# A change to a kernel

A Trainium2 kernel in raw Bass. Each change is traced through the code before it is run; then its result is given, and at the end why.

## The inputs

From the reference program:

~~~python
kernel_name = 'mk_conv_seq_d1_conv_nchw128_1b53e5'
~~~

The reference program's inputs, by name, type and shape:

~~~text
x: float32 [16, 128, 64, 64]
L0_conv_fc1_w: float32 [256, 128]
L0_conv_fc1_b: float32 [256]
L0_conv_dw_w: float32 [256, 1, 3, 3]
L0_conv_dw_b: float32 [256]
L0_conv_in_proj_w: float32 [512, 256]
L0_conv_in_proj_b: float32 [512]
L0_conv_x_proj_w: float32 [2, 48, 256]
L0_conv_dt_proj_w: float32 [2, 256, 16]
L0_conv_dt_proj_b: float32 [2, 256]
L0_conv_A_log: float32 [2, 256, 16]
L0_conv_Ds: float32 [2, 256]
L0_conv_out_norm_w: float32 [256]
L0_conv_out_norm_b: float32 [256]
L0_conv_out_proj_w: float32 [256, 256]
L0_conv_out_proj_b: float32 [256]
L0_conv_norm_w: float32 [256]
L0_conv_norm_b: float32 [256]
L0_conv_fc2_w: float32 [128, 256]
L0_conv_fc2_b: float32 [128]
~~~

## The kernel

This version passes the check below. Parts that the changes do not touch are left out, as marked.

~~~python
from contextlib import ExitStack
import numpy as np
import concourse.bass as bass
from concourse import mybir
ALU = mybir.AluOpType
ACT = mybir.ActivationFunctionType
F32 = mybir.dt.float32
BF16 = mybir.dt.bfloat16
IMAGES, DIM, H, W = 16, 128, 64, 64
P = 128
INNER, STATES, RANK, DIRS = 256, 16, 16, 2
HALVES = INNER // P
TOKENS = H * W
WIN = 512
WINS = TOKENS // WIN
BLOCKS = WIN // P
HALF = WIN // 2
PRES = TOKENS // HALF
ROWS = HALF // W
# ... lines 20 to 30 stand in the diff
class Step:
    def __init__(self, b, k, w, parity, first_image, last_image):
        self.b, self.k, self.w, self.parity = b, k, w, parity
        self.s = b * STEPS + k * WINS + w
        self.static_w = w if isinstance(w, int) else None
        w0 = self.static_w
        self.first = first_image and k == 0 and w0 == 0
        self.last = last_image and k == 1 and w0 == WINS - 1
        self.pre = not last_image
        self.pre_index = (b + 1) * PRES + k * WINS + w
# ... lines 41 to 50 left out
        self.keep_y0 = self.left == 0
        self.keep_window = WINS - 1 if (k == 1 and w0 == 0) else w - 1
# ... lines 53 to 66 left out
        self.post1_before = (k == 1 and (w0 is None or w0 >= 2)) or (k == 0 and w0 in (0, 1) and not first_image)
        self.p1_before = self.p2
# ... lines 69 to 84 left out
def blocks_of(window):
    if isinstance(window, int):
        return slice(window * BLOCKS, (window + 1) * BLOCKS)
    return bass.ds(window * BLOCKS, BLOCKS)
def wait(engine, sem, value):
    if isinstance(value, int) and value <= 0:
        return
    engine.wait_ge(sem, value)
def build(nc, d):
    ctx = ExitStack()
    with ctx:
        def sb(name, shape, dt=F32):
            return ctx.enter_context(nc.sbuf_tensor(name, shape, dt))
        def ps(name, shape):
            return ctx.enter_context(nc.psum_tensor(name, shape, F32))
        def sem(name):
# ... lines 101 to 111 stand in the diff
        in_b = sb("in_b", [1, 2 * INNER])
        ones = sb("ones", [1, HALF])
        low_w = sb("low_w", [P, HALVES, LOW])
        dt_w = sb("dt_w", [LOW, INNER])
        dt_b = sb("dt_b", [P, HALVES])
        A = sb("A", [P, DIRS, HALVES, STATES])
        D = sb("D", [P, DIRS, HALVES])
        D_sum = sb("D_sum", [P, HALVES])
# ... lines 120 to 123 left out
        out_w = sb("out_w", [P, HALVES, INNER])
        out_b = sb("out_b", [1, INNER])
# ... lines 126 to 130 left out
        hidden = sb("hidden", [P, HALVES, HALF])
        xi_out = sb("xi_out", [P, HALVES, HALF])
        z_out = sb("z_out", [P, HALVES, HALF])
        xi = [sb(f"xi{i}", [P, HALVES, WIN]) for i in range(2)]
        dt = [sb(f"dt{i}", [P, HALVES, WIN]) for i in range(2)]
        dtx = [sb(f"dtx{i}", [P, HALVES, WIN]) for i in range(2)]
# ... lines 137 to 151 stand in the diff
        gated = sb("gated", [P, HALVES, WIN])
        z_in = sb("z_in", [P, HALVES, WIN])
        o = sb("o", [P, BLOCKS, INNER])
        o_t = sb("o_t", [P, HALVES, WIN])
        x_in = sb("x_in", [P, WIN])
# ... lines 157 to 172 stand in the diff
        s_const = sem("constants_loaded")
        s_setup_dve = sem("setup_vector")
        s_setup_act = sem("setup_scalar")
        s_setup_pe = sem("setup_tensor")
        s_halo = sem("halo_loaded")
        s_xi_in = sem("xi_window_loaded")
        s_z_in = sem("z_window_loaded")
        s_x_in = sem("x_window_loaded")
        s_xi_st = sem("xi_stored")
# ... lines 182 to 189 stand in the diff
        s_h1 = sem("h1_ready")
        s_h = sem("h_ready")
        s_carry = sem("carry_saved")
        s_hc = sem("hc_ready")
        s_y = sem("y_added")
        s_skip = sem("skip_ready")
        s_skip_y = sem("skip_added")
        s_y0 = sem("y0_saved")
# ... lines 198 to 205 stand in the diff
        s_lin = sem("dt_linear_copied")
        s_cap = sem("dt_capped")
        s_e = sem("dt_exp_ready")
        s_ln = sem("dt_log_ready")
        s_dt = sem("dt_ready")
        s_dtx = sem("dtx_ready")
        s_conv = sem("conv_ready")
        s_hid = sem("hidden_ready")
        s_xip = sem("xi_projected")
        s_zp = sem("z_projected")
        s_xia = sem("xi_ready")
        s_za = sem("z_ready")
        s_stat = [sem("norm1_stats"), sem("norm2_stats")]
# ... lines 219 to 224 stand in the diff
        s_gz = sem("gated_ready")
        s_op = sem("out_projected")
        s_o = sem("out_projection_copied")
        s_t2 = sem("norm2_transposed")
        s_ot = sem("norm2_transposed_copied")
        s_fc2 = sem("fc2_ready")
        s_res = sem("result_ready")
# ... lines 232 to 238 stand in the diff
            (edge_scale, d["edge_scale"]),
            (in_w[:, :, :], d["in_w_t"].rearrange("(a p) n -> p a n", p=P)),
            (in_b[:, :], d["in_b"]),
            (A[:, :, :, :], d["A_log"].rearrange("p (k a n) -> p k a n", k=DIRS, a=HALVES)),
            (D[:, :, :], d["Ds"].rearrange("p (k a) -> p k a", k=DIRS)),
# ... lines 244 to 255 left out
        def _(sp):
# ... lines 257 to 282 left out
            def store_pre(q, b, hw):
# ... lines 284 to 288 left out
                wait(sp, s_za, q + 1)
                sp.dma_start(z_to, z_out[:, :, :]).then_inc(s_z_st, 16)
            def load_window(s1, b, k, win, par, skips=0):
                src = xi_dram[b, :, :, win * WIN:(win + 1) * WIN]
                stored = 16 * (b * PRES + 2 * win + 2)
                ahead(skips, stored, s1 - 1, 2 * s1, src)
                wait(sp, s_skip, skips)
                wait(sp, s_xi_st, stored)
                wait(sp, s_dtx, s1 - 1)
                wait(sp, s_low, s1 - 1)
# ... lines 299 to 305 stand in the diff
                stored = 16 * (b * PRES + 2 * win + 2)
                ahead(p, stored, src)
                wait(sp, s_gz, p)
                wait(sp, s_z_st, stored)
                sp.dma_start(z_in[:, :, :], src).then_inc(s_z_in, 16)
            def load_x(p, b, win):
                src = x_flat[b, :, win * WIN:(win + 1) * WIN]
                ahead(p, src)
                wait(sp, s_res, p)
                sp.dma_start(x_in[:, :], src).then_inc(s_x_in, 16)
# ... lines 316 to 367 left out
        def _(pe):
            mm = nc.tensor.matmul
            def turn(out, in_, start):
                return mm(out, in_, ident[:, :], is_transpose=True, start=start, stop=True, skip_group_check=True)
            pe.wait_ge(s_const, 16 * len(constants))
            for a in range(HALVES):
                last = mm(post_bank[:, 0:1], fc2_w[:, a, :], norm2_b[:, a:a + 1], start=(a == 0), stop=(a == HALVES - 1))
            last.then_inc(s_setup_pe, 1)
            def conv(q, lo, hi):
                for i in range(lo, hi):
                    a, tap = divmod(i, TAPS + 1)
                    out = pre_bank[:, a * HALF:(a + 1) * HALF]
                    if tap < TAPS:
                        dy, dx = divmod(tap, 3)
                        last = mm(out, conv_w[:, tap, a * P:(a + 1) * P], x_halo[:, dy:dy + ROWS, dx:dx + W],
                                  start=(tap == 0), stop=False)
                    else:
# ... lines 385 to 410 stand in the diff
                if n == 0:
                    if left == 0:
                        pe.wait_ge(s_y0, st.kept_before + 1)
                    elif left == 1:
# ... lines 415 to 421 stand in the diff
                pe.wait_ge(s_skip, count)
                for a in range(HALVES):
                    for j in range(BLOCKS):
                        last = turn(y_bank[:, j, a * P:(a + 1) * P], skip[:, a, j * P:(j + 1) * P], start=False)
                last.then_inc(s_skip_y, 1)
            def turn1(p, a):
                if a == 0:
                    pe.wait_ge(s_norm[0], p + 1)
                else:
                    pe.wait_ge(s_g, 2 * p + 1)
# ... lines 432 to 449 stand in the diff
                else:
                    pe.wait_ge(s_ot, 2 * p + 1)
                for j in range(BLOCKS):
                    last = turn(post_bank[:, j * P:(j + 1) * P], o[:, j, a * P:(a + 1) * P], start=True)
                last.then_inc(s_t2, 1)
            def fc2(p):
                pe.wait_ge(s_ot, 2 * p + 2)
                for c in range(HALVES):
# ... lines 458 to 478 stand in the diff
                s, par, nxt = st.s, st.parity, 1 - st.parity
# ... lines 480 to 523 stand in the diff
                    if st.post1:
                        if n == 10:
                            if st.post2:
                                pe.wait_ge(s_res, st.p2 + 1)
# ... lines 528 to 551 stand in the diff
        @block.scalar
        def _(act):
            run = nc.scalar.activation
            nc.scalar.preload_act_table_set(LN_EXP_SET)
# ... lines 556 to 561 stand in the diff
            def silu_xi_z(q):
                act.wait_ge(s_xip, q + 1)
                wait(act, s_xi_st, 16 * q)
                run(xi_out[:, :, :], pre_bank[:, :].rearrange("p (a n) -> p a n", a=HALVES), ACT.Silu).then_inc(s_xia, 1)
# ... lines 566 to 579 stand in the diff
                    wait(act, s_dt, s1)
                run(dt_lin[:, a, :], pre_bank[:, :], ACT.Identity, bias=dt_b[:, a:a + 1]).then_inc(s_lin, 1)
            def dt_softplus(s1):
                act.wait_ge(s_cap, s1 + 1)
                run(dt_exp[:, :, :], dt_exp[:, :, :], ACT.Exp).then_inc(s_e, 1)
                act.wait_ge(s_e, s1 + 1)
                run(dt_exp[:, :, :], dt_exp[:, :, :], ACT.Ln, bias=1.0).then_inc(s_ln, 1)
            def decays(st, n):
# ... lines 588 to 591 left out
                for a in range(HALVES):
                    last = run(decay[:, n % RING, a, :], dt[st.parity][:, a, :], ACT.Exp, scale=A[:, st.k, a, n:n + 1])
                last.then_inc(s_decay, 1)
            def affine1(p, a):
                act.wait_ge(s_t1, 2 * p + a + 1)
                run(gated[:, a, :], post_bank[:, :], ACT.Identity, bias=norm1_b[:, a:a + 1],
                    scale=norm1_w[:, a:a + 1]).then_inc(s_g, 1)
            def copy_o(p, a):
                act.wait_ge(s_op, 2 * p + a + 1)
                nc.scalar.copy(o[:, 2 * a:2 * a + 2, :], post_bank[:, :].rearrange("p (j n) -> p j n", j=2)).then_inc(s_o, 1)
            def copy_ot(p, a):
                act.wait_ge(s_t2, 2 * p + a + 1)
# ... lines 604 to 609 stand in the diff
            with act.Fori(1, PRES) as q:
                silu_hidden(q)
# ... lines 612 to 686 stand in the diff
        def _(dve):
            V = nc.vector
            dve.wait_ge(s_const, 16 * len(constants))
            V.memset(x_halo[:, :, :], 0.0).then_inc(s_setup_dve, 1)
            V.memset(ones[:, :], 1.0).then_inc(s_setup_dve, 1)
            V.memset(minus_half[:, :], -0.5).then_inc(s_setup_dve, 1)
            V.tensor_tensor(conv_w[:, :, :], dw_all, fc1_t.rearrange("p (t n) -> p t n", t=1).broadcast_to((P, TAPS, INNER)),
                            ALU.mult).then_inc(s_setup_dve, 1)
            V.tensor_tensor(edge_w[:, :], edge_w[:, :], edge_scale, ALU.mult).then_inc(s_setup_dve, 1)
            V.tensor_tensor(D_sum[:, :], D[:, 0, :], D[:, 1, :], ALU.add).then_inc(s_setup_dve, 1)
            dve.wait_ge(s_setup_act, 1)
            V.tensor_scalar(A[:, :, :, :], A[:, :, :, :], -1.0, None, ALU.mult).then_inc(s_setup_dve, 1)
            dve.wait_ge(s_setup_pe, 1)
            V.tensor_tensor(fc2_b[:, :], post_bank[:, 0:1], fc2_b_in, ALU.add).then_inc(s_setup_dve, 1)
            V.tensor_tensor(fc2_w[:, :, :], fc2_w[:, :, :],
# ... lines 702 to 725 stand in the diff
                dve.wait_ge(s_stat[i], BLOCKS * (p + 1))
                V.memset(var_eps[i][:, :], EPS).then_inc(s_ve[i], 1)
                for j in range(BLOCKS):
                    V.bn_aggr(moments[i][:, j, :], stats[i][:, j, :]).then_inc(s_mom[i], 1)
# ... lines 730 to 741 stand in the diff
                wait(dve, s_t1, 2 * p)
                dve.wait_ge(s_y0, p + 1)
                V.tensor_tensor(yt[:, :, :], y_bank[:, :, :], y0[:, blocks_of(window), :],
                                ALU.add).then_inc(s_yt, 1)
                dve.wait_ge(s_yt, p + 1)
            def finish_out(p):
                dve.wait_ge(s_fc2, p + 1)
                dve.wait_ge(s_x_in, 16 * (p + 1))
# ... lines 750 to 820 stand in the diff
            G = nc.gpsimd
            def inverse_root(i, p):
                pool.wait_ge(s_ve[i], 2 * p + 2)
                G.tensor_tensor(rstd[i][:, :], var_eps[i][:, :], minus_half[:, :], ALU.pow).then_inc(s_rstd[i], 1)
            def gate(p):
# ... lines 826 to 847 stand in the diff
            inverse_root(1, end - 2)
            gate(end - 1)
            inverse_root(1, end - 1)
def edge_table():
    inside = np.ones((PRES, TAPS + 1, ROWS, W), np.float32)
    for tap in range(TAPS):
# ... lines 854 to 859 left out
            inside[:, tap, :, 0] = 0
        if dx == 2:
# ... lines 862 to 888 stand in the diff
        "dw_rep": np.broadcast_to(get["dw_w"].reshape(INNER, TAPS).T.reshape(1, TAPS * INNER), (P, TAPS * INNER)),
        "edge_w": np.concatenate([get["dw_w"].reshape(INNER, TAPS).T, get["dw_b"].reshape(1, INNER)]),
# ... lines 891 to 897 stand in the diff
        "Ds": get["Ds"].reshape(DIRS, HALVES, P).transpose(2, 0, 1).reshape(P, -1),
        "norm1_w": get["out_norm_w"].reshape(HALVES, P).T,
        "norm1_b": get["out_norm_b"].reshape(HALVES, P).T,
        "norm2_w": get["norm_w"].reshape(HALVES, P).T,
        "norm2_b": get["norm_b"].reshape(HALVES, P).T,
# ... lines 903 to 917 left out
~~~

## The check

Each version is built for the chip and then run in the instruction-level simulator with its race detector on. The run must end, and the outputs must be finite and agree with the reference within bounds. A version can fail by a data race, a semaphore race, a deadlock, NaN or inf, wrong values, a read of memory that it has not written, or a refusal by the build. The simulator fills memory that was never written with NaN and refuses most reads of bytes that still belong to an earlier tile.

## Change 1, to the kernel above

~~~diff
--- before.py
+++ after.py
@@ -20,11 +20,14 @@
 STEPS = DIRS * WINS
 TAPS = 9
 PARTS = 3
-SPREAD = PARTS * 2 * STATES
-LOW = SPREAD + RANK
+SPREAD = PARTS * STATES
+C_AT, DT_AT = 64, 96
+LOW = DT_AT + RANK
 EPS = 1e-6
 RING = 4
-LAG = 2
+LAG = 3
+C_PAIRS = 4
+C_RING = 2 * C_PAIRS
 EXP_CAP = 40.0
 LN_EXP_SET = "natural_log_exp_and_others"
 SILU_SET = "silu_and_others"
@@ -101,11 +104,12 @@
             return ctx.enter_context(nc.semaphore(name))
         x_flat = d["x"].rearrange("b c h w -> b c (h w)")
         out_flat = d["out"].rearrange("b c h w -> b c (h w)")
+        c_dram = nc.dram_tensor("c_scratch", (2, STATES, WIN), F32, kind="Internal").ap()
         xi_dram = nc.dram_tensor("xi_scratch", (IMAGES, P, HALVES, TOKENS), F32, kind="Internal").ap()
         z_dram = nc.dram_tensor("z_scratch", (IMAGES, P, HALVES, TOKENS), F32, kind="Internal").ap()
         ident = sb("ident", [P, P])
-        select = sb("select", [SPREAD, 2 * STATES, P], BF16)
-        part_weight = sb("part_weight", [SPREAD, 2])
+        select = sb("select", [SPREAD, STATES, P], BF16)
+        minus = sb("minus", [SPREAD, 2, LOW], BF16)
         conv_w = sb("conv_w", [P, TAPS, INNER])
         edge_w = sb("edge_w", [TAPS + 1, INNER])
         in_w = sb("in_w", [P, HALVES, 2 * INNER])
@@ -137,15 +141,14 @@
         parts = [sb(f"parts{i}", [SPREAD, WIN], BF16) for i in range(2)]
         part_high = sb("part_high", [SPREAD, WIN], BF16)
         part_mid = sb("part_mid", [SPREAD, WIN], BF16)
-        part_rest = sb("part_rest", [SPREAD, WIN])
-        low_dt = sb("low_dt", [LOW, WIN])
+        low_rows = sb("low_rows", [LOW, WIN])
         dt_lin = sb("dt_lin", [P, HALVES, WIN])
         dt_exp = sb("dt_exp", [P, HALVES, WIN])
         skip = sb("skip", [P, HALVES, WIN])
         decay = sb("decay", [P, RING, HALVES, WIN])
-        c_rows = sb("c_rows", [P, RING, WIN])
+        c_rows = sb("c_rows", [P, C_RING, WIN])
         h = sb("h", [P, RING, HALVES, WIN])
-        hc = sb("hc", [P, 2, HALVES, WIN])
+        hc = sb("hc", [P, RING, HALVES, WIN])
         carry = sb("carry", [P, STATES, HALVES])
         y0 = sb("y0", [P, TOKENS // P, INNER])
         yt = sb("yt", [P, BLOCKS, INNER])
@@ -157,16 +160,17 @@
         result = sb("result", [P, WIN])
         stats = [sb(f"stats{i}", [P, BLOCKS, 6]) for i in range(2)]
         moments = [sb(f"moments{i}", [P, BLOCKS, 2]) for i in range(2)]
+        shift = [sb(f"shift{i}", [P, BLOCKS]) for i in range(2)]
         var_eps = [sb(f"var_eps{i}", [P, BLOCKS]) for i in range(2)]
         rstd = [sb(f"rstd{i}", [P, BLOCKS]) for i in range(2)]
-        select_f32 = y0[0:SPREAD, 0:2 * STATES, 0:P]
+        select_f32 = y0[0:SPREAD, 0:STATES, 0:P]
+        minus_f32 = y0[0:SPREAD, STATES:STATES + 2, 0:LOW]
         dw_all = h[:, :, :, :].rearrange("p a b c -> p (a b c)")[:, 0:TAPS * INNER].rearrange("p (a b) -> p a b", a=TAPS)
         fc1_t = decay[:, 0, 0, 0:INNER]
         edge_scale = decay[0:TAPS + 1, 1, 0, 0:INNER]
         fc2_b_in = c_rows[:, 0, 0:1]
         b_bank = [ps(f"b_bank{i}", [P, WIN]) for i in range(2)]
-        u_bank = ps("u_bank", [P, WIN])
-        c_bank = ps("c_bank", [P, WIN])
+        u_bank = [ps(f"u_bank{a}", [P, WIN]) for a in range(HALVES)]
         y_bank = ps("y_bank", [P, BLOCKS, INNER])
         post_bank = ps("post_bank", [P, WIN])
         pre_bank = ps("pre_bank", [P, WIN])
@@ -182,8 +186,8 @@
         s_z_st = sem("z_stored")
         s_out_st = sem("output_stored")
         s_b = sem("b_broadcast")
-        s_c = sem("c_broadcast")
-        s_cc = sem("c_copied")
+        s_cst = sem("c_stored")
+        s_c = [sem(f"c_pair{i}_loaded") for i in range(C_PAIRS)]
         s_decay = sem("decay_ready")
         s_u1 = sem("u1_ready")
         s_u0 = sem("u0_ready")
@@ -198,8 +202,8 @@
         s_yt = sem("y_total_ready")
         s_low = sem("low_ranks_ready")
         s_high = sem("part_high_ready")
-        s_lowdt = sem("low_dt_copied")
-        s_rest = sem("part_rest_ready")
+        s_lowr = sem("low_rows_copied")
+        s_sub = sem("part_subtracted")
         s_mid = sem("part_mid_ready")
         s_parts = sem("parts_ready")
         s_dtp = sem("dt_projected")
@@ -219,6 +223,7 @@
         s_mom = [sem("norm1_moments"), sem("norm2_moments")]
         s_ve = [sem("norm1_var_eps"), sem("norm2_var_eps")]
         s_rstd = [sem("norm1_rstd"), sem("norm2_rstd")]
+        s_shift = [sem("norm1_shift"), sem("norm2_shift")]
         s_norm = [sem("norm1_done"), sem("norm2_done")]
         s_t1 = sem("norm1_transposed")
         s_g = sem("norm1_affine_done")
@@ -232,7 +237,7 @@
         constants = [
             (ident[:, :], d["ident"]),
             (select_f32, d["select"].rearrange("r (j p) -> r j p", p=P)),
-            (part_weight[:, :], d["part_weight"]),
+            (minus_f32, d["minus"].rearrange("r (i m) -> r i m", m=LOW)),
             (dw_all, d["dw_rep"].rearrange("p (t n) -> p t n", t=TAPS)),
             (fc1_t, d["fc1_t"]),
             (edge_w[:, :], d["edge_w"]),
@@ -299,7 +304,7 @@
                 wait(sp, s_lin, 2 * s1)
                 sp.dma_start(xi[par][:, :, :], src).then_inc(s_xi_in, 16)
                 sp.dma_start(low_w[:, :, :], d["low_w"][k].rearrange("(a p) n -> p a n", p=P)).then_inc(s_xi_in, 16)
-                sp.dma_start(dt_w[SPREAD:LOW, :], d["dt_w_t"][k]).then_inc(s_xi_in, 16)
+                sp.dma_start(dt_w[DT_AT:LOW, :], d["dt_w_t"][k]).then_inc(s_xi_in, 16)
                 sp.dma_start(dt_b[:, :], d["dt_b"][k]).then_inc(s_xi_in, 16)
             def load_z(p, b, win):
                 src = z_dram[b, :, :, win * WIN:(win + 1) * WIN]
@@ -385,26 +390,34 @@
                         last = mm(out, edge_w[:, a * P:(a + 1) * P], edge_rows[:, :], start=False, stop=True)
                 if hi == HALVES * (TAPS + 1):
                     last.then_inc(s_conv, 1)
-            def in_proj(bank, base, done):
-                for a in range(HALVES):
-                    out = bank[:, a * HALF:(a + 1) * HALF]
-                    cols = slice(base + a * P, base + (a + 1) * P)
-                    for c in range(HALVES):
-                        mm(out, in_w[:, c, cols], hidden[:, c, :], start=(c == 0), stop=False)
-                    last = mm(out, in_b[:, cols], ones[:, :], start=False, stop=True)
-                last.then_inc(done, 1)
+            def in_proj(bank, base, a, done):
+                out = bank[:, a * HALF:(a + 1) * HALF]
+                cols = slice(base + a * P, base + (a + 1) * P)
+                for c in range(HALVES):
+                    mm(out, in_w[:, c, cols], hidden[:, c, :], start=(c == 0), stop=False)
+                last = mm(out, in_b[:, cols], ones[:, :], start=False, stop=True)
+                if a == HALVES - 1:
+                    last.then_inc(done, 1)
             def low_ranks(s1, par):
                 pe.wait_ge(s_xi_in, 64 * (s1 + 1))
                 for c in range(HALVES):
                     last = mm(pre_bank[0:LOW, :], low_w[:, c, :], xi[par][:, c, :], start=(c == 0), stop=(c == HALVES - 1))
                 last.then_inc(s_low, 1)
+            def subtract(s1, i):
+                if i == 0:
+                    pe.wait_ge(s_lowr, s1 + 1)
+                    pe.wait_ge(s_high, s1 + 1)
+                else:
+                    pe.wait_ge(s_mid, s1 + 1)
+                part = part_high if i == 0 else part_mid
+                mm(pre_bank[0:LOW, :], minus[:, i, :], part[:, :], start=False, stop=True,
+                   skip_group_check=True).then_inc(s_sub, 1)
             def dt_proj(s1, a):
                 if a == 0:
-                    pe.wait_ge(s_lowdt, s1 + 1)
-                    pe.wait_ge(s_rest, s1 + 1)
+                    pe.wait_ge(s_parts, s1 + 1)
                 else:
                     pe.wait_ge(s_lin, 2 * s1 + 1)
-                mm(pre_bank[:, :], dt_w[SPREAD:LOW, a * P:(a + 1) * P], low_dt[SPREAD:LOW, :],
+                mm(pre_bank[:, :], dt_w[DT_AT:LOW, a * P:(a + 1) * P], low_rows[DT_AT:LOW, :],
                    start=True, stop=True).then_inc(s_dtp, 1)
             def add_y(s, n, left, st):
                 pe.wait_ge(s_hc, s * STATES + n + 1)
@@ -415,7 +428,7 @@
                         pe.wait_ge(s_yt, st.p1 + 1)
                 for a in range(HALVES):
                     for j in range(BLOCKS):
-                        last = turn(y_bank[:, j, a * P:(a + 1) * P], hc[:, n % 2, a, j * P:(j + 1) * P],
+                        last = turn(y_bank[:, j, a * P:(a + 1) * P], hc[:, n % RING, a, j * P:(j + 1) * P],
                                     start=(n == 0 and a == 0 and j % 2 == 0))
                 last.then_inc(s_y, 1)
             def add_skip(count):
@@ -432,18 +445,19 @@
                 for j in range(BLOCKS):
                     last = turn(post_bank[:, j * P:(j + 1) * P], yt[:, j, a * P:(a + 1) * P], start=True)
                 last.then_inc(s_t1, 1)
-            def out_proj(p, a):
-                if a == 0:
-                    pe.wait_ge(s_gz, p + 1)
-                else:
-                    pe.wait_ge(s_o, 2 * p + 1)
-                for jj in range(2):
-                    j = 2 * a + jj
-                    out = post_bank[:, jj * INNER:(jj + 1) * INNER]
-                    for c in range(HALVES):
-                        mm(out, gated[:, c, j * P:(j + 1) * P], out_w[:, c, :], start=(c == 0), stop=False)
-                    last = mm(out, ones[:, 0:P], out_b[:, :], start=False, stop=True)
-                last.then_inc(s_op, 1)
+            def out_proj(p, a, jj):
+                if jj == 0:
+                    if a == 0:
+                        pe.wait_ge(s_gz, p + 1)
+                    else:
+                        pe.wait_ge(s_o, 2 * p + 1)
+                j = 2 * a + jj
+                out = post_bank[:, jj * INNER:(jj + 1) * INNER]
+                for c in range(HALVES):
+                    mm(out, gated[:, c, j * P:(j + 1) * P], out_w[:, c, :], start=(c == 0), stop=False)
+                last = mm(out, ones[:, 0:P], out_b[:, :], start=False, stop=True)
+                if jj == 1:
+                    last.then_inc(s_op, 1)
             def turn2(p, a):
                 if a == 0:
                     pe.wait_ge(s_norm[1], p + 1)
@@ -458,21 +472,25 @@
                     last = mm(post_bank[:, :], fc2_w[:, c, :], o_t[:, c, :], start=(c == 0), stop=(c == HALVES - 1))
                 last.then_inc(s_fc2, 1)
             pe.wait_ge(s_setup_dve, SETUP_DVE)
-            pe.wait_ge(s_setup_act, 2)
+            pe.wait_ge(s_setup_act, 3)
             def pre_alone(q):
                 pe.wait_ge(s_halo, 48 * (q + 1))
                 wait(pe, s_xia, q)
                 conv(q, 0, HALVES * (TAPS + 1))
                 pe.wait_ge(s_hid, q + 1)
-                in_proj(pre_bank, 0, s_xip)
+                for a in range(HALVES):
+                    in_proj(pre_bank, 0, a, s_xip)
                 wait(pe, s_za, q)
-                in_proj(post_bank, INNER, s_zp)
+                for a in range(HALVES):
+                    in_proj(post_bank, INNER, a, s_zp)
             pre_alone(0)
             with pe.Fori(1, PRES) as q:
                 pre_alone(q)
             pe.wait_ge(s_xia, PRES)
             pe.wait_ge(s_za, PRES)
             low_ranks(0, 0)
+            subtract(0, 0)
+            subtract(0, 1)
             dt_proj(0, 0)
             dt_proj(0, 1)
             def step(st):
@@ -480,44 +498,45 @@
                 for n in range(STATES):
                     if n == 0:
                         pe.wait_ge(s_parts, s + 1)
-                    wait(pe, s_h, s * STATES + n - 1)
+                    wait(pe, s_u0, s * STATES + n - 1)
                     mm(b_bank[n % 2][:, :], select[:, n, :], parts[par][:, :], start=True, stop=True).then_inc(s_b, 1)
-                    wait(pe, s_cc, s * STATES + n)
-                    mm(c_bank[:, :], select[:, STATES + n, :], parts[par][:, :], start=True, stop=True).then_inc(s_c, 1)
                     if n >= LAG:
                         add_y(s, n - LAG, st.left, st)
                     elif not st.first:
                         add_y(s - 1, STATES - LAG + n, None, st)
-                    if st.k == 1 and n == 8:
+                    if st.k == 1 and n == 5:
                         add_skip(st.b * WINS + st.w + 1)
                     if not st.last:
-                        if n == 3:
+                        if n == 4:
                             if st.finish:
                                 pe.wait_ge(s_xia, st.pre_index)
                             low_ranks(s + 1, nxt)
-                        if n == 6:
-                            dt_proj(s + 1, 0)
-                        if n == 7:
-                            dt_proj(s + 1, 1)
+                        if n in (5, 6):
+                            subtract(s + 1, n - 5)
+                        if n in (7, 8):
+                            dt_proj(s + 1, n - 7)
                     if st.pre:
                         if n == 9:
                             pe.wait_ge(s_halo, 48 * (st.pre_index + 1))
                             pe.wait_ge(s_lin, 2 * (s + 1) + 2)
                         if 9 <= n < 13:
                             conv(st.pre_index, 5 * (n - 9), 5 * (n - 8))
-                        if n == 14:
-                            pe.wait_ge(s_hid, st.pre_index + 1)
-                            in_proj(pre_bank, 0, s_xip)
-                    if n == 1 and st.finish:
-                        if st.post1_before:
+                        if n in (14, 15):
+                            if n == 14:
+                                pe.wait_ge(s_hid, st.pre_index + 1)
+                            in_proj(pre_bank, 0, n - 14, s_xip)
+                    if n < 2 and st.post1_before:
+                        out_proj(st.p1_before, 1, n)
+                    if n in (2, 3) and st.finish:
+                        if n == 2 and st.post1_before:
                             pe.wait_ge(s_o, 2 * st.p1_before + 2)
-                        in_proj(post_bank, INNER, s_zp)
+                        in_proj(post_bank, INNER, n - 2, s_zp)
                     if st.post2:
-                        if n == 4:
+                        if n == 6:
                             if st.finish:
                                 pe.wait_ge(s_za, st.pre_index)
                             turn2(st.p2, 0)
-                        if n == 6:
+                        if n == 7:
                             turn2(st.p2, 1)
                         if n == 8:
                             fc2(st.p2)
@@ -528,24 +547,27 @@
                             elif st.finish:
                                 pe.wait_ge(s_za, st.pre_index)
                             turn1(st.p1, 0)
-                        if n == 12:
+                        if n == 11:
                             turn1(st.p1, 1)
-                        if n == 14:
-                            out_proj(st.p1, 0)
-                        if n == 15:
-                            out_proj(st.p1, 1)
+                        if n in (13, 14):
+                            out_proj(st.p1, 0, n - 13)
             walk(pe, step)
             end = IMAGES * WINS
             s_end = IMAGES * STEPS
             for n in range(STATES - LAG, STATES):
                 add_y(s_end - 1, n, None, None)
+            out_proj(end - 2, 1, 0)
+            out_proj(end - 2, 1, 1)
             for p in (end - 2, end - 1):
                 if p == end - 1:
                     pe.wait_ge(s_res, p)
                     turn1(p, 0)
                     turn1(p, 1)
-                    out_proj(p, 0)
-                    out_proj(p, 1)
+                    for a in range(2):
+                        out_proj(p, a, 0)
+                        out_proj(p, a, 1)
+                else:
+                    pe.wait_ge(s_o, 2 * p + 2)
                 turn2(p, 0)
                 turn2(p, 1)
                 fc2(p)
@@ -556,6 +578,7 @@
             act.wait_ge(s_const, 16 * len(constants))
             run(A[:, :, :, :], A[:, :, :, :], ACT.Exp).then_inc(s_setup_act, 1)
             nc.scalar.copy(select[:, :, :], select_f32).then_inc(s_setup_act, 1)
+            nc.scalar.copy(minus[:, :, :], minus_f32).then_inc(s_setup_act, 1)
             def silu_hidden(q):
                 act.wait_ge(s_conv, q + 1)
                 run(hidden[:, :, :], pre_bank[:, :].rearrange("p (a n) -> p a n", a=HALVES), ACT.Silu).then_inc(s_hid, 1)
@@ -566,14 +589,29 @@
                 act.wait_ge(s_zp, q + 1)
                 wait(act, s_z_st, 16 * q)
                 run(z_out[:, :, :], post_bank[:, :].rearrange("p (a n) -> p a n", a=HALVES), ACT.Silu).then_inc(s_za, 1)
-            def split_high(s1):
+            def split_high(s1, par):
                 act.wait_ge(s_low, s1 + 1)
+                wait(act, s_cst, 16 * s1)
+                wait(act, s_dtp, 2 * s1)
+                nc.scalar.copy(low_rows[C_AT:LOW, :], pre_bank[C_AT:LOW, :]).then_inc(s_lowr, 1)
+                wait(act, s_sub, 2 * s1)
                 nc.scalar.copy(part_high[:, :], pre_bank[0:SPREAD, :]).then_inc(s_high, 1)
-                nc.scalar.copy(low_dt[SPREAD:LOW, :], pre_bank[SPREAD:LOW, :]).then_inc(s_lowdt, 1)
+                act.wait_ge(s_lowr, s1 + 1)
+                for i in range(C_PAIRS):
+                    wait(act, s_c[i], 32 * s1)
+                nc.scalar.dma_start(c_dram[par], low_rows[C_AT:C_AT + STATES, :]).then_inc(s_cst, 16)
             def split_mid(s1):
-                act.wait_ge(s_rest, s1 + 1)
-                wait(act, s_parts, s1)
-                nc.scalar.copy(part_mid[:, :], part_rest[:, :]).then_inc(s_mid, 1)
+                act.wait_ge(s_sub, 2 * s1 + 1)
+                nc.scalar.copy(part_mid[:, :], pre_bank[0:SPREAD, :]).then_inc(s_mid, 1)
+            def split_low(s1, par):
+                act.wait_ge(s_sub, 2 * s1 + 2)
+                nc.scalar.copy(parts[par][:, :], pre_bank[0:SPREAD, :]).then_inc(s_parts, 1)
+            def load_c(s1, par, m):
+                act.wait_ge(s_cst, 16 * (s1 + 1))
+                wait(act, s_hc, s1 * STATES + 2 * m + 2 - C_RING)
+                at = 2 * (m % C_PAIRS)
+                src = c_dram[par:par + 1, 2 * m:2 * m + 2, :].broadcast_to((P, 2, WIN))
+                nc.scalar.dma_start(c_rows[:, at:at + 2, :], src).then_inc(s_c[m % C_PAIRS], 16)
             def dt_linear(s1, a):
                 act.wait_ge(s_dtp, 2 * s1 + a + 1)
                 if a == 0:
@@ -604,6 +642,11 @@
                 if a == 0:
                     wait(act, s_fc2, p)
                 nc.scalar.copy(o_t[:, a, :], post_bank[:, :]).then_inc(s_ot, 1)
+            def normalize(i, buf, p):
+                act.wait_ge(s_shift[i], p + 1)
+                for j in range(BLOCKS):
+                    last = run(buf[:, j, :], buf[:, j, :], ACT.Identity, bias=shift[i][:, j:j + 1], scale=rstd[i][:, j:j + 1])
+                last.then_inc(s_norm[i], 1)
             nc.scalar.preload_act_table_set(SILU_SET)
             silu_hidden(0)
             silu_xi_z(0)
@@ -612,75 +655,87 @@
                 silu_xi_z(q)
             nc.scalar.preload_act_table_set(LN_EXP_SET)
             act.wait_ge(s_setup_dve, SETUP_DVE)
-            split_high(0)
+            split_high(0, 0)
             split_mid(0)
+            split_low(0, 0)
+            load_c(0, 0, 0)
+            load_c(0, 0, 1)
             dt_linear(0, 0)
             dt_linear(0, 1)
             dt_softplus(0)
             def step(st):
-                s, par = st.s, st.parity
+                s, par, nxt = st.s, st.parity, 1 - st.parity
                 decays(st, 0)
                 decays(st, 1)
                 for n in range(STATES):
-                    act.wait_ge(s_c, s * STATES + n + 1)
-                    wait(act, s_hc, s * STATES + n - RING + 1)
-                    nc.scalar.copy(c_rows[:, n % RING, :], c_bank[:, :]).then_inc(s_cc, 1)
                     if n + 2 < STATES:
                         decays(st, n + 2)
-                    if n == 0:
-                        if st.post1_before:
-                            copy_o(st.p1_before, 1)
-                        if st.k == 1:
-                            wait(act, s_skip_y, st.b * WINS + st.w)
-                            act.wait_ge(s_xi_in, 64 * (s + 1))
-                            for a in range(HALVES):
-                                last = run(skip[:, a, :], xi[par][:, a, :], ACT.Copy, scale=D_sum[:, a:a + 1])
-                            last.then_inc(s_skip, 1)
-                    if n == 2:
-                        if st.keep_y0:
-                            act.wait_ge(s_y, s * STATES)
-                            wait(act, s_yt, st.b * WINS)
-                            nc.scalar.copy(y0[:, blocks_of(st.keep_window), :], y_bank[:, :, :]).then_inc(s_y0, 1)
-                        if st.finish:
-                            nc.scalar.preload_act_table_set(SILU_SET)
-                            silu_xi_z(st.pre_index - 1)
-                            nc.scalar.preload_act_table_set(LN_EXP_SET)
+                    if n % 2 == 0:
+                        m = n // 2 + 2
+                        if m < STATES // 2:
+                            load_c(s, par, m)
+                        elif not st.last:
+                            load_c(s + 1, nxt, m - STATES // 2)
+                    if n == 0 and st.k == 1:
+                        wait(act, s_skip_y, st.b * WINS + st.w)
+                        act.wait_ge(s_xi_in, 64 * (s + 1))
+                        for a in range(HALVES):
+                            last = run(skip[:, a, :], xi[par][:, a, :], ACT.Copy, scale=D_sum[:, a:a + 1])
+                        last.then_inc(s_skip, 1)
+                    if n == 1 and st.post1_before:
+                        copy_o(st.p1_before, 1)
+                    if n == 2 and st.keep_y0:
+                        act.wait_ge(s_y, s * STATES)
+                        wait(act, s_yt, st.b * WINS)
+                        nc.scalar.copy(y0[:, blocks_of(st.keep_window), :], y_bank[:, :, :]).then_inc(s_y0, 1)
+                    if n == 3 and st.finish:
+                        nc.scalar.preload_act_table_set(SILU_SET)
+                        silu_xi_z(st.pre_index - 1)
+                        nc.scalar.preload_act_table_set(LN_EXP_SET)
                     if not st.last:
                         if n == 4:
-                            split_high(s + 1)
+                            split_high(s + 1, nxt)
                         if n == 5:
                             split_mid(s + 1)
+                        if n == 6:
+                            split_low(s + 1, nxt)
                         if n == 7:
                             dt_linear(s + 1, 0)
                         if n == 8:
                             dt_linear(s + 1, 1)
                         if n == 10:
                             dt_softplus(s + 1)
+                    if st.post2:
+                        if n == 5:
+                            normalize(1, o, st.p2)
+                        if n == 6:
+                            copy_ot(st.p2, 0)
+                        if n == 7:
+                            copy_ot(st.p2, 1)
+                    if st.post1:
+                        if n == 8:
+                            normalize(0, yt, st.p1)
+                        if n == 10:
+                            affine1(st.p1, 0)
+                        if n == 11:
+                            affine1(st.p1, 1)
                     if st.pre and n == 13:
                         nc.scalar.preload_act_table_set(SILU_SET)
                         silu_hidden(st.pre_index)
                         nc.scalar.preload_act_table_set(LN_EXP_SET)
-                    if st.post2:
-                        if n == 5:
-                            copy_ot(st.p2, 0)
-                        if n == 7:
-                            copy_ot(st.p2, 1)
-                    if st.post1:
-                        if n == 11:
-                            affine1(st.p1, 0)
-                        if n == 13:
-                            affine1(st.p1, 1)
-                        if n == 15:
-                            copy_o(st.p1, 0)
+                    if st.post1 and n == 14:
+                        copy_o(st.p1, 0)
             walk(act, step)
             end = IMAGES * WINS
             copy_o(end - 2, 1)
+            normalize(0, yt, end - 1)
             for p in (end - 2, end - 1):
                 if p == end - 1:
                     affine1(p, 0)
                     affine1(p, 1)
                     copy_o(p, 0)
                     copy_o(p, 1)
+                normalize(1, o, p)
                 copy_ot(p, 0)
                 copy_ot(p, 1)
         @block.vector
@@ -702,24 +757,12 @@
                             norm2_w[:, :].rearrange("p (a n) -> p a n", n=1).broadcast_to((P, HALVES, DIM)),
                             ALU.mult).then_inc(s_setup_dve, 1)
             dve.wait_ge(s_setup_dve, SETUP_DVE)
-            def split_rest(s1):
-                dve.wait_ge(s_high, s1 + 1)
-                V.scalar_tensor_tensor(out=part_rest[:, :], in0=part_high[:, :], scalar=part_weight[:, 0:1],
-                                       in1=pre_bank[0:SPREAD, :], op0=ALU.mult, op1=ALU.add).then_inc(s_rest, 1)
-            def split_low(s1, par):
-                dve.wait_ge(s_mid, s1 + 1)
-                V.scalar_tensor_tensor(out=parts[par][:, :], in0=part_mid[:, :], scalar=part_weight[:, 1:2],
-                                       in1=part_rest[:, :], op0=ALU.mult, op1=ALU.add).then_inc(s_parts, 1)
             def dt_cap(s1):
                 dve.wait_ge(s_lin, 2 * s1 + 2)
                 V.tensor_scalar(dt_exp[:, :, :], dt_lin[:, :, :], EXP_CAP, None, ALU.min).then_inc(s_cap, 1)
             def dt_max(s1, par):
                 dve.wait_ge(s_ln, s1 + 1)
                 V.tensor_tensor(dt[par][:, :, :], dt_exp[:, :, :], dt_lin[:, :, :], ALU.max).then_inc(s_dt, 1)
-            def dt_times_x(s1, par):
-                dve.wait_ge(s_xi_in, 64 * (s1 + 1))
-                dve.wait_ge(s_dt, s1 + 1)
-                V.tensor_tensor(dtx[par][:, :, :], dt[par][:, :, :], xi[par][:, :, :], ALU.mult).then_inc(s_dtx, 1)
             def norm_stats(i, src, p):
                 for j in range(BLOCKS):
                     V.bn_stats(stats[i][:, j, :], src[:, j, :]).then_inc(s_stat[i], 1)
@@ -730,12 +773,11 @@
                 dve.wait_ge(s_ve[i], 2 * p + 1)
                 dve.wait_ge(s_mom[i], BLOCKS * (p + 1))
                 V.tensor_tensor(var_eps[i][:, :], var_eps[i][:, :], moments[i][:, :, 1], ALU.add).then_inc(s_ve[i], 1)
-            def normalize(i, src, p):
+            def norm_shift(i, p):
                 dve.wait_ge(s_rstd[i], p + 1)
-                for j in range(BLOCKS):
-                    last = V.tensor_scalar(src[:, j, :], src[:, j, :], moments[i][:, j, 0:1], rstd[i][:, j:j + 1],
-                                           ALU.subtract, ALU.mult)
-                last.then_inc(s_norm[i], 1)
+                wait(dve, s_norm[i], p)
+                V.scalar_tensor_tensor(out=shift[i][:, :], in0=moments[i][:, :, 0], scalar=-1.0, in1=rstd[i][:, :],
+                                       op0=ALU.mult, op1=ALU.mult).then_inc(s_shift[i], 1)
             def total_y(s, p, window):
                 dve.wait_ge(s_y, s * STATES)
                 dve.wait_ge(s_skip_y, p + 1)
@@ -750,71 +792,68 @@
                 wait(dve, s_out_st, 16 * p)
                 V.scalar_tensor_tensor(out=result[:, :], in0=post_bank[:, :], scalar=fc2_b[:, 0:1], in1=x_in[:, :],
                                        op0=ALU.add, op1=ALU.add).then_inc(s_res, 1)
-            split_rest(0)
-            split_low(0, 0)
             dt_cap(0)
             dt_max(0, 0)
-            dt_times_x(0, 0)
             def step(st):
                 s, par, nxt, k = st.s, st.parity, 1 - st.parity, st.k
                 way = slice(None) if k == 0 else slice(WIN - 1, None, -1)
                 end = WIN - 1 if k == 0 else 0
+                def make_u(n, a, done):
+                    V.tensor_tensor(u_bank[a][:, :], dtx[par][:, a, :], b_bank[n % 2][:, :], ALU.mult).then_inc(done, 1)
+                def scan(n, a, done):
+                    V.tensor_tensor_scan(h[:, n % RING, a, way], decay[:, n % RING, a, way], u_bank[a][:, way],
+                                         0.0 if st.static_w == 0 else carry[:, n, a:a + 1],
+                                         ALU.mult, ALU.add).then_inc(done, 1)
+                def keep_carry(n):
+                    V.tensor_copy(carry[:, n - RING + 1:n + 1, :], h[:, :, :, end]).then_inc(s_carry, 1)
                 for n in range(STATES):
                     count = s * STATES + n
                     if n == 0:
                         dve.wait_ge(s_dtx, s + 1)
                     dve.wait_ge(s_b, count + 1)
                     wait(dve, s_h1, count)
-                    V.tensor_tensor(u_bank[:, :], dtx[par][:, 1, :], b_bank[n % 2][:, :], ALU.mult).then_inc(s_u1, 1)
+                    make_u(n, 1, s_u1)
+                    wait(dve, s_h, count)
+                    if n and n % RING == 0:
+                        keep_carry(n - 1)
+                    make_u(n, 0, s_u0)
                     dve.wait_ge(s_u1, count + 1)
-                    V.tensor_tensor(b_bank[n % 2][:, :], dtx[par][:, 0, :], b_bank[n % 2][:, :], ALU.mult).then_inc(s_u0, 1)
                     dve.wait_ge(s_decay, count + 1)
                     wait(dve, s_hc, count - RING + 1)
-                    zero = st.static_w == 0
-                    if not zero:
-                        dve.wait_ge(s_carry, (s - 1) * (STATES // RING) + n // RING + 1)
-                    V.tensor_tensor_scan(h[:, n % RING, 1, way], decay[:, n % RING, 1, way], u_bank[:, way],
-                                         0.0 if zero else carry[:, n, 1:2], ALU.mult, ALU.add).then_inc(s_h1, 1)
+                    wait(dve, s_carry, s * (STATES // RING) + n // RING)
+                    scan(n, 1, s_h1)
                     dve.wait_ge(s_u0, count + 1)
-                    V.tensor_tensor_scan(h[:, n % RING, 0, way], decay[:, n % RING, 0, way], b_bank[n % 2][:, way],
-                                         0.0 if zero else carry[:, n, 0:1], ALU.mult, ALU.add).then_inc(s_h, 1)
-                    if n % RING == RING - 1:
-                        dve.wait_ge(s_h, count + 1)
-                        V.tensor_copy(carry[:, n - RING + 1:n + 1, :], h[:, :, :, end]).then_inc(s_carry, 1)
+                    scan(n, 0, s_h)
                     if not st.last:
-                        if n == 4:
-                            split_rest(s + 1)
-                        if n == 5:
-                            split_low(s + 1, nxt)
                         if n == 9:
                             dt_cap(s + 1)
                         if n == 11:
                             dt_max(s + 1, nxt)
-                        if n == 12:
-                            dt_times_x(s + 1, nxt)
                     if st.post2:
-                        if n == 1:
+                        if n == 2:
                             dve.wait_ge(s_o, 2 * st.p2 + 2)
                             norm_stats(1, o, st.p2)
-                        if n == 3:
-                            normalize(1, o, st.p2)
-                        if n == 8:
+                        if n == 4:
+                            norm_shift(1, st.p2)
+                        if n == 9:
                             finish_out(st.p2)
                     if st.post1:
-                        if n == 2:
+                        if n == 3:
                             total_y(s, st.p1, st.p1_window)
                             norm_stats(0, yt, st.p1)
-                        if n == 5:
-                            normalize(0, yt, st.p1)
+                        if n == 6:
+                            norm_shift(0, st.p1)
+                dve.wait_ge(s_h, (s + 1) * STATES)
+                keep_carry(STATES - 1)
             walk(dve, step)
             end = IMAGES * WINS
             total_y(IMAGES * STEPS, end - 1, 0)
             norm_stats(0, yt, end - 1)
-            normalize(0, yt, end - 1)
+            norm_shift(0, end - 1)
             for p in (end - 2, end - 1):
                 dve.wait_ge(s_o, 2 * p + 2)
                 norm_stats(1, o, p)
-                normalize(1, o, p)
+                norm_shift(1, p)
                 finish_out(p)
         @block.gpsimd
         def _(pool):
@@ -826,22 +865,30 @@
                 pool.wait_ge(s_g, 2 * p + 2)
                 pool.wait_ge(s_z_in, 16 * (p + 1))
                 G.tensor_tensor(gated[:, :, :], gated[:, :, :], z_in[:, :, :], ALU.mult).then_inc(s_gz, 1)
+            def dt_times_x(s1, par):
+                pool.wait_ge(s_xi_in, 64 * (s1 + 1))
+                pool.wait_ge(s_dt, s1 + 1)
+                G.tensor_tensor(dtx[par][:, :, :], dt[par][:, :, :], xi[par][:, :, :], ALU.mult).then_inc(s_dtx, 1)
             pool.wait_ge(s_setup_dve, SETUP_DVE)
+            dt_times_x(0, 0)
             def step(st):
                 for n in range(STATES):
                     count = st.s * STATES + n
                     pool.wait_ge(s_h, count + 1)
-                    pool.wait_ge(s_cc, count + 1)
-                    wait(pool, s_y, count - 1)
-                    G.tensor_tensor(hc[:, n % 2, :, :], h[:, n % RING, :, :],
-                                    c_rows[:, n % RING, :].rearrange("p (a n) -> p a n", a=1).broadcast_to((P, HALVES, WIN)),
+                    if n % 2 == 0:
+                        pool.wait_ge(s_c[n // 2 % C_PAIRS], 16 * (2 * st.s + n // C_RING + 1))
+                    wait(pool, s_y, count - RING + 1)
+                    G.tensor_tensor(hc[:, n % RING, :, :], h[:, n % RING, :, :],
+                                    c_rows[:, n % C_RING, :].rearrange("p (a n) -> p a n", a=1).broadcast_to((P, HALVES, WIN)),
                                     ALU.mult).then_inc(s_hc, 1)
-                    if st.post2 and n == 1:
+                    if st.post2 and n == 2:
                         inverse_root(1, st.p2)
-                    if st.post1 and n == 3:
+                    if st.post1 and n == 4:
                         inverse_root(0, st.p1)
-                    if st.post1 and n == 13:
+                    if st.post1 and n == 11:
                         gate(st.p1)
+                    if not st.last and n == 12:
+                        dt_times_x(st.s + 1, 1 - st.parity)
             walk(pool, step)
             end = IMAGES * WINS
             inverse_root(0, end - 1)
@@ -862,27 +909,29 @@
             inside[:, tap, :, W - 1] = 0
     return inside.reshape(PRES, TAPS + 1, HALF)
 def select_table():
-    table = np.zeros((SPREAD, 2 * STATES, P), np.float32)
+    table = np.zeros((SPREAD, STATES, P), np.float32)
     for r in range(SPREAD):
-        table[r, r % (2 * STATES), :] = 1
-    return table.reshape(SPREAD, 2 * STATES * P)
-def part_table():
-    table = np.zeros((SPREAD, 2), np.float32)
-    table[2 * STATES:, 0] = -1
-    table[4 * STATES:, 1] = -1
-    return table
+        table[r, r % STATES, :] = 1
+    return table.reshape(SPREAD, STATES * P)
+def minus_table():
+    table = np.zeros((SPREAD, 2, LOW), np.float32)
+    for i in range(2):
+        for r in range((i + 1) * STATES, SPREAD):
+            table[r, i, r] = -1
+    return table.reshape(SPREAD, 2 * LOW)
 def kernel(**inputs):
     import concourse.bacc as bacc
     from concourse.bass_utils import run_bass_kernel_spmd
     get = {n.removeprefix("L0_conv_"): np.asarray(a) for n, a in inputs.items()}
     xw = get["x_proj_w"]
-    bc = xw[:, RANK:, :]
+    B, C = xw[:, RANK:RANK + STATES, :], xw[:, RANK + STATES:, :]
+    gap = np.zeros((DIRS, C_AT - SPREAD, INNER), np.float32)
     one_row = np.ones((1, INNER), np.float32)
     arrays = {
         "x": get["x"],
         "ident": np.eye(P, dtype=np.float32),
         "select": select_table(),
-        "part_weight": part_table(),
+        "minus": minus_table(),
         "edge_rows": edge_table(),
         "zero_row": np.zeros((P, W), np.float32),
         "fc1_t": get["fc1_w"].T,
@@ -891,7 +940,7 @@
         "edge_scale": np.concatenate([np.broadcast_to(get["fc1_b"].reshape(1, INNER), (TAPS, INNER)), one_row]),
         "in_w_t": get["in_proj_w"].T,
         "in_b": get["in_proj_b"].reshape(1, 2 * INNER),
-        "low_w": np.concatenate([bc, bc, bc, xw[:, :RANK, :]], axis=1).transpose(0, 2, 1),
+        "low_w": np.concatenate([B, B, B, gap, C, gap, xw[:, :RANK, :]], axis=1).transpose(0, 2, 1),
         "dt_w_t": get["dt_proj_w"].transpose(0, 2, 1),
         "dt_b": get["dt_proj_b"].reshape(DIRS, HALVES, P).transpose(0, 2, 1),
         "A_log": get["A_log"].reshape(DIRS, HALVES, P, STATES).transpose(2, 0, 1, 3).reshape(P, -1),
~~~

### Trace

1. Hunks in order.
- Constants: `SPREAD` 96 to 48, `C_AT` 64, `DT_AT` 96, `LOW` 112, `LAG` 3, `C_PAIRS` 4, `C_RING` 8.
- Buffers: `c_dram`, `minus`, `low_rows` and `shift` are new; `part_rest`, `part_weight` and `c_bank` go; `c_rows` has 8 slots, `hc` 4, `u_bank` two banks.
- Semaphores: `s_cst`, `s_c[0..3]`, `s_lowr`, `s_sub`, `s_shift` replace `s_cc`, `s_lowdt`, `s_rest`.
- SP: `dt_w` rows 96:112.
- PE: `subtract`, split `in_proj` and `out_proj`, new places, no C broadcast.
- ACT: new `split_high`, `split_low`, `load_c`, `normalize`.
- DVE: two u banks, delayed `keep_carry`, `norm_shift`.
- Pool: `dt_times_x` moves here; `hc` uses four slots.
- Host: tables and `low_w` in the new row layout.

2. Space. PSUM: two `b_bank`, two `u_bank`, `y_bank` 4*256*4 = 4096 bytes = two banks, `post_bank` and `pre_bank`: eight of eight. SBUF growth: `c_rows` +8192, `hc` +8192, `select` -4096, `part_rest` -2048, `minus` +448, little else: about +10.4 KiB. The printed buffers sum near 199 KiB, against about 208 KiB usable. Some small buffers are left out, so the exact total cannot be formed, but nothing printed shows an overflow.

3. Layout of the projection. `low_w` holds B three times in rows 0:48, 16 gap rows, C in 64:80, 16 gap rows, dt ranks in 96:112: 48+16+16+16+16 = 112 = `LOW`. `low_rows[C_AT:LOW]` starts at partition 64 on both sides, and `dt_w[DT_AT:LOW]` with `low_rows[DT_AT:LOW]` has both operands at partition 96. Legal.

4. Does `subtract` accumulate as meant? `low_ranks` starts the group over partitions 0:112, setting the bits; `start=False` then adds. `minus[:, 0, :]` has -1 at r = 16..47, `minus[:, 1, :]` at 32..47, so `split_low` gets high, mid and rest. PE waits `s_lowr` and `s_high` before the first subtraction and `s_mid` before the second; ACT waits `s_sub` 2*s1+1 and 2*s1+2. Engines alternate on `pre_bank`. `minus` is written by the third ACT setup increment and PE waits `s_setup_act` 3. Its staging view `y0[0:48, 16:18, 0:112]` is disjoint from `select_f32`, in the constants list.

5. DVE u and scan, step 0. At n=0, `make_u` fills both banks, one PSUM input each. At n=4, `wait(dve, s_h, 4)` precedes `keep_carry(3)`, and scans wait `s_carry` 0*4+1, so `h` slot 0 is not overwritten before it is saved. `b_bank[n % 2]` is rewritten by PE after `s_u0` reaches s*16+n-1, so u(n-2) is finished. Closed.

6. Pool side. `hc[:, n % RING]` is rewritten after `s_y >= count - 3`, so count-4 is added. `c_rows` pair m%4 is reloaded after `s_hc >= s1*16 + 2m - 6`: for m=4 that is 2, so pair 0 was consumed. Pool waits `s_c[n//2 % 4]` at 16*(2s + n//8 + 1): for s=0, 16 at n=0 and 32 at n=8. Two loads on one semaphore are separated by the consumer, so the shared-semaphore hazard in the Trainium skill's "DMA: Bandwidth & Descriptors" does not arise.

7. ACT ordering, the new waits in `split_high`. The lines are `for i in range(C_PAIRS): wait(act, s_c[i], 32 * s1)` and then the store into `c_dram[par]`. Are those 32*s1 increments reachable when ACT gets there? For s1=0 the value is 0 and is skipped. Before the walk ACT issues `load_c(0, 0, 0)` and `load_c(0, 0, 1)`: `s_c[0]` and `s_c[1]` get 16 each.

8. Step 0 on ACT, in queue order. At n=0, `m = n // 2 + 2` = 2: `s_c[2]` to 16. At n=2, m=3: `s_c[3]` to 16. At n=4, m=4: after `s_hc >= 2` the load brings `s_c[0]` to 32. The same trip then calls `split_high(1, 1)`, because `if not st.last: if n == 4` follows the load block. It waits `s_c[0] >= 32`, met, then `s_c[1] >= 32`.

9. Who gives `s_c[1]` its second 16? Only `load_c` with m % 4 = 1. The next is m=5, issued by ACT at n=6, later in the same program. m=6 and m=7 for `s_c[2]` and `s_c[3]` come at n=8 and n=10. The printed kernel has no other incrementer of `s_c`. The wait is therefore on an instruction behind it on the same engine.

10. Could step 0 be `last`, or the trip differ? `last` needs `last_image` with k=1 and w0=WINS-1; step 0 is k=0, w=0. The two `c_dram` halves alternate by parity, so the store of s1=1 goes into half 1, which step 0's loads do not read; the wait asks for all of step 0's loads anyway. Nothing relaxes it.

11. What stops with ACT. Decays up to n=6 were issued before the wait. `low_rows` and `part_high` copies are already issued, so PE passes `subtract(1, 0)`, then stalls on `s_mid` at n=6, DVE on `s_decay` or `s_b`, Pool on `s_h`. No queue advances to free ACT.

12. Other places. `normalize` on ACT waits `s_shift`, which DVE raises after `s_rstd`; Pool's `inverse_root` at n=2 precedes DVE's `norm_shift` at n=4. `dt_times_x` waits `s_dt` and `s_xi_in`. `out_proj` of the second half moves to the next step's n=0,1 with `copy_o` at n=1. No fault is seen before step 0, n=4.

13. Weighing. The stall at `split_high(1, 1)` depends on no timing: `s_c[1]` stands at 16, 32 is demanded, and the missing load lies behind the wait on the same queue. It is met in the first window of the first image, before any output. The forecast is a deadlock.

Verdict before the run: it deadlocks (chance of passing: 3 in 100).

### Result

The version deadlocked.

~~~text
DeadlockException: Deadlock detected!
simulate(): machine quiescent with 40 timeline(s) still parked — deadlock:
  core 0 I-11924: parked on SemWait { wait: SyncWait { sync_type: semaphore, id: 114, ant_name: Some("c_pair1_loaded"), wait_mode: sem_ge_imm, wait_value: Some(32), wait_reg: None }, receive_overhead_ns: 4 }
  core 0 I-1606: parked on SemWait { wait: SyncWait { sync_type: semaphore, id: 133, ant_name: Some("part_mid_ready"), wait_mode: sem_ge_imm, wait_value: Some(2), wait_reg: None }, receive_overhead_ns: 29 }
~~~

## Trying a fix

Steps 8 and 9 found it: `c_pair1_loaded` parked at 32 is `s_c[1]` in `split_high(1, 1)`; `part_mid_ready` at 2 is `subtract(1, 1)` stalled behind it. The count must cover only loads through step s1-2, the half's last readers: 32 * (s1 - 1).

~~~diff
--- before.py
+++ after.py
@@ -599,5 +599,5 @@
                 act.wait_ge(s_lowr, s1 + 1)
                 for i in range(C_PAIRS):
-                    wait(act, s_c[i], 32 * s1)
+                    wait(act, s_c[i], 32 * (s1 - 1))
                 nc.scalar.dma_start(c_dram[par], low_rows[C_AT:C_AT + STATES, :]).then_inc(s_cst, 16)
             def split_mid(s1):
~~~

At s1=1 the wait becomes 0 and is skipped; at s1=2 it asks for 32, given by step 0's two loads per pair. Later loads are ordered after the counted ones through Pool's `s_c` wait and `s_hc`, so the uncounted increments should not race. The half being overwritten has no reader left. The remaining risk is a fault the early stop hid, in the new post-processing places, left-out lines or the SBUF total; the walked orders look closed. Chance of passing: 80 in 100.

The patched version passed the check.

The patched version passed, so the first deadlock is gone and no second one hid behind it in the simulator; it was not run on a chip. The patch cures the fault. The store still waits for every load that read its `c_dram` half, so it gives up no part of the change, and the printed code shows no other place to mend. The run tested none of the change's hunks alone.

## Why change 1 failed

A queue runs in order, so a wait must not ask for an increment that only a later instruction of the same queue gives. Here only ACT's own `load_c` raises `s_c`, and `split_high(1, 1)` asks `s_c[1]` for the load that ACT issues two trips later. Before the change there was no `c_dram` to guard: PE refilled `c_bank` after `s_cc`, which ACT raised by copying it into `c_rows`, and ACT waited on PE's `s_c`. PE waited only for the copy of an earlier broadcast, and ACT for a broadcast that PE could issue by then, so in this handover neither waited on a later instruction of its own queue. A chip would hang too (not run).

The trace in hindsight. The forecast was right, by the real cause. Steps 8 and 9 decided it, and step 11's PE stall on `s_mid` agrees with the message.

Step 2 is false in "sum near 199 KiB": the printed buffers add up to 200,256 bytes, about 195.6 KiB. Nothing rested on it, and the run got past the build, which settles the space doubt left by the omitted buffers.

Recounted and holding: 10.4 KiB of growth, the -1 rows 16 to 47 and 32 to 47, the `s_hc >= 2` bound, the 16 and 32 Pool waits. The patched version's pass bears out steps 4, 5, 6 and 12 in the simulator only.

To carry over. When a software-pipelined helper for step s + 1 is called in the middle of step s, count what its new semaphore wait has been given by that trip, and check whether the missing increments are issued later on the same queue. For a buffer whose two halves alternate by step, the write for step s + 1 must wait for the uses of step s - 1, not for those of step s.
